# A change to a kernel

A Trainium2 kernel in raw Bass. Each change is traced through the code before it is run; then its result is given, and at the end why.

## The inputs

From the reference program:

~~~python
kernel_name = 'mk_prb_d1_jaxref_r8_ddfff2'
_drawn_inputs = setup_inputs
def setup_inputs(seed: int=0):
    np.random.seed(seed)
    _w = jnp.asarray
    def _L0_attn_setup():
        import jax, jax.numpy as jnp
        import numpy as np
        D_MODEL = 128
        N_HEADS = 16
        HEAD_DIM = D_MODEL // N_HEADS
        ROPE_BASE = 10000.0
        def _rope(q, k):
            S, Dh = (q.shape[1], q.shape[-1])
            inv_freq = 1.0 / ROPE_BASE ** (jnp.arange(0, Dh, 2, dtype=jnp.float32) / Dh)
            t = jnp.arange(S, dtype=jnp.float32)
            freqs = jnp.outer(t, inv_freq)
            emb = jnp.concatenate([freqs, freqs], axis=-1)
            cos = jnp.cos(emb)[None, :, None, :]
            sin = jnp.sin(emb)[None, :, None, :]
            def rotate_half(v):
                v1, v2 = (v[..., :Dh // 2], v[..., Dh // 2:])
                return jnp.concatenate([-v2, v1], axis=-1)
            return (q * cos + rotate_half(q) * sin, k * cos + rotate_half(k) * sin)
        key = jax.random.key(seed)
        ks = jax.random.split(key, 5)
        B, S = (1, 512)
        scale = 1.0 / np.sqrt(D_MODEL)
        x = jax.random.normal(ks[0], (B, S, D_MODEL), dtype=jnp.float32)
        Wq = jax.random.normal(ks[1], (D_MODEL, D_MODEL), dtype=jnp.float32) * scale
        Wk = jax.random.normal(ks[2], (D_MODEL, D_MODEL), dtype=jnp.float32) * scale
        Wv = jax.random.normal(ks[3], (D_MODEL, D_MODEL), dtype=jnp.float32) * scale
        Wo = jax.random.normal(ks[4], (D_MODEL, D_MODEL), dtype=jnp.float32) * scale
        return {'x': x, 'Wq': Wq, 'Wk': Wk, 'Wv': Wv, 'Wo': Wo}
    _L0_attn_in = _L0_attn_setup()
    def _L0_ffn_setup():
        import jax, jax.numpy as jnp
        import numpy as np
        B, N, C, F, E, K = (2, 256, 128, 512, 8, 2)
        key = jax.random.key(seed)
        k = jax.random.split(key, 6)
        xavier1 = float(np.sqrt(6.0 / (C + F)))
        xavier2 = float(np.sqrt(6.0 / (F + C)))
        return {'x': jax.random.normal(k[0], (B, N, C), dtype=jnp.float32), 'router_w': jax.random.normal(k[1], (E, C), dtype=jnp.float32) * 0.01, 'w1': jax.random.uniform(k[2], (E, F, C), dtype=jnp.float32, minval=-xavier1, maxval=xavier1), 'b1': jnp.zeros((E, F), dtype=jnp.float32), 'w2': jax.random.uniform(k[3], (E, C, F), dtype=jnp.float32, minval=-xavier2, maxval=xavier2), 'b2': jnp.zeros((E, C), dtype=jnp.float32)}
    _L0_ffn_in = _L0_ffn_setup()
    _d = {'L0_attn_x': _L0_attn_in['x'], 'L0_attn_Wq': _L0_attn_in['Wq'], 'L0_attn_Wk': _L0_attn_in['Wk'], 'L0_attn_Wv': _L0_attn_in['Wv'], 'L0_attn_Wo': _L0_attn_in['Wo'], 'L0_ffn_router_w': _L0_ffn_in['router_w'], 'L0_ffn_w1': _L0_ffn_in['w1'], 'L0_ffn_b1': _L0_ffn_in['b1'], 'L0_ffn_w2': _L0_ffn_in['w2'], 'L0_ffn_b2': _L0_ffn_in['b2']}
    _x0 = _d['L0_attn_x']
    _d['L0_attn_x'] = jax.random.normal(jax.random.fold_in(jax.random.key(seed), 1), (4, 1024, 128), dtype=_x0.dtype)
    del _x0
    return _d
def setup_inputs(seed=0):
    import zlib
    import numpy as np
    out = dict(_drawn_inputs(seed))
    spreads = {'L0_ffn_b1': (0.0, 0.1), 'L0_ffn_b2': (0.0, 0.1)}
    factors = {}
    for name, (base, spread) in spreads.items():
        noise = np.random.default_rng([zlib.crc32(name.encode()), seed]).standard_normal(out[name].shape)
        drawn = base * np.exp(spread * noise) if base else spread * noise
        out[name] = jnp.asarray(drawn.astype(out[name].dtype))
    for name, factor in factors.items():
        out[name] = (out[name] * factor).astype(out[name].dtype)
    return out
~~~

## The kernel

This version passes the check below. Parts that the changes do not touch are left out, as marked.

~~~python
from contextlib import ExitStack
import concourse.bass as bass
from concourse import mybir
F32 = mybir.dt.float32
BF16 = mybir.dt.bfloat16
F32R = mybir.dt.float32r
I32 = mybir.dt.int32
ACT = mybir.ActivationFunctionType
ALU = mybir.AluOpType
AX_X = mybir.AxisListType.X
P = 128
B, S, C = 4, 1024, 128
T = S // P
NT = B * T
H, DH = 16, 8
HG = 4
G = H // HG
UNITS = B * G
E, F = 8, 512
FC = F // P
HALF = 512
CK = HALF // P
PARTS = 2
KROWS = PARTS * PARTS * DH
KALL = KROWS + 2
HALF_P = P // 2
PAIRS = HG // 2
SCALE = DH ** -0.5
BIG = 1e30
EPS = 1e-5
SLOTS = 2 * B * S
ROUND = P
TILES = SLOTS // P + E
WIDE = F + FC + F
GOT = 8
LAST = UNITS - G
class Steps:
    def __init__(self, eng, sem, base=0):
        self.eng, self.sem, self.base, self.n = eng, sem, base, 0
    def done(self, ins):
        ins.then_inc(self.sem, 1)
        self.n += 1
    def settle(self):
        self.eng.wait_ge(self.sem, self.base + self.n)
def past(n):
    return not (isinstance(n, int) and n == 0)
def more(u, n):
    return not isinstance(u, int) or u + n < UNITS
def all_units(eng, unit, between_first=None, before_last=None):
    for r in range(G):
        unit(r, r)
    if between_first:
        between_first()
    with eng.Fori(1, B - 1) as b:
        for r in range(G):
            unit(b * G + r, r)
    if before_last:
        before_last()
    for r in range(G):
        unit(LAST + r, r)
def all_tiles(eng, tile):
    for r in range(4):
        tile(r, r)
    with eng.Fori(1, TILES // 4 - 1) as i:
        for r in range(4):
            tile(i * 4 + r, r)
    for r in range(4):
        tile(TILES - 4 + r, r)
def more_sequences(b):
    return not isinstance(b, int) or b + 1 < B
def max_items():
    pieces = [[(0, 0, 0), (CK, 1, 1)], [(1, 0, 0), (CK + 1, 1, 1)], [(2, 0, 0)], [(CK + 2, 1, 1)], [(3, 0, 0)],
              [(CK + 3, 1, 1)]] + [[(qb, 0, 2)] for qb in range(CK, T)]
    return [(hp, subs) for subs in pieces for hp in range(PAIRS)]
def piece_width(qb, c):
    return min((qb + 1) * P - c * HALF, HALF)
def attention_steps():
    return [(c, kb, max(0, kb - 4 * c) * P) for c in range(2) for kb in range(4 * c + 4)]
def plan_items(counts, first, turn):
    steps = len(counts)
    plan, n = [[] for _ in range(steps)], 0
    for ahead, places in ((2, range(first, steps)), (1, range(turn))):
        for j in places:
            plan[j] = [(ahead, n + i) for i in range(counts[j])]
            n += counts[j]
    return plan
def block_program(nc, x, w_projs, router, w_experts, b2, rope_t, consts, masks, out,
                  parts_d, zero_rows_d, heads_d, slots_in_d, slots_out_d, sums_d):
    ctx = ExitStack()
    with ctx:
        def sb(name, shape, dt=F32):
            return ctx.enter_context(nc.sbuf_tensor(name, shape, dt))
        def psum(name, shape):
            return ctx.enter_context(nc.psum_tensor(name, shape, F32))
        def sem(name):
            return ctx.enter_context(nc.semaphore(name))
        ITEMS, STEPS = max_items(), attention_steps()
        NI, NS = len(ITEMS), len(STEPS)
        MI = NI + 1
        early = sb("early", [P, E * WIDE])
        x_all = early[:, 0:NT * C].rearrange("p (t c) -> p t c", c=C)
        tq, tk, qr, kr = (early[:, NT * C + i * S:NT * C + (i + 1) * S] for i in range(4))
        xn_all = sb("xn_all", [P, NT, C])
        acc = xn_all
        tiles_s = sb("tiles_s", [P, T, C])
        xn = tiles_s[:]
        staged = sb("staged", [P, 2, WIDE])
        halves = staged[:, 1, 0:6 * NT].rearrange("p (t n) -> p t n", n=6)
        mean_var = staged[:, 1, 6 * NT:8 * NT].rearrange("p (t n) -> p t n", n=2)
        std, rstd = (staged[:, 1, i * NT:(i + 1) * NT] for i in (8, 9))
        xnT = sb("xnT", [P, S])
        q_high = sb("q_high", [P, S])
        k_high = sb("k_high", [P, 3 * HALF])
        tabs = sb("tabs", [P, 2, S])
        cos_s, sin_s = tabs[:, 0, :], tabs[:, 1, :]
        b2_blk = tabs[:].rearrange("p a (t c) -> p (a t) c", c=C)
        w_proj = sb("w_proj", [P, 7, C])
        w_router = sb("w_router", [P, E])
        v_all = sb("v_all", [P, UNITS, T, HG * DH])
        logits = sb("logits", [P, NT, E])
        rt = [staged[:, 0, i * NT * E:(i + 1) * NT * E].rearrange(
            "p (t e) -> p t e", e=E) for i in range(4)]
        rt2 = [staged[:, 1, i * NT * E:(i + 1) * NT * E] for i in range(4)]
        below = xnT[:, 0:TILES * E].rearrange("p (j e) -> p j e", e=E)
        ends = xnT[:, TILES * E:TILES * (E + 1)]
        gates = logits
        share = sb("share", [P, 2, NT])
        r_s = sb("r_s", [P, 4, NT])
        r_e = sb("r_e", [P, 4, E])
        r_i = sb("r_i", [P, 2, E], I32)
        slot = sb("slot", [P, 2, NT], I32)
        expert = sb("expert", [P, TILES], I32)
        NMASK = 3 * P + HALF_P
        NCONST = 3 * P + E + NT * E + TILES
        const_s = sb("const_s", [P, NCONST])
        ident = const_s[:, 0:P]
        sum_rows = const_s[:, 2 * P:3 * P]
        em8 = const_s[:, 3 * P:3 * P + E]
        inner = const_s[:, 3 * P + E:3 * P + E + NT * E]
        starts = const_s[:, 3 * P + E + NT * E:NCONST]
        masks_b = sb("masks_b", [P, NMASK], BF16)
        pick_b = [masks_b[:, i * P:(i + 1) * P] for i in range(2)]
        hide_b = [masks_b[:, 2 * P:3 * P], masks_b[:, 3 * P:3 * P + HALF_P]]
        before_b = sb("before_b", [P, P], BF16)
        ones_b = sb("ones_b", [P, P], BF16)
        chosen_b = rt2[3].bitcast(BF16)[:, 0:NT * E]
        eps_s = sb("eps_s", [P, 1])
        table_s = sb("table_s", [P, 2])
        stacks = [sb(f"stack{i}", [P, 2, PAIRS, S], F32R) for i in range(4)]
        qstk = [[t[g * HALF_P:g * HALF_P + KALL, 0, :, :] for g in range(2)] for t in stacks]
        kstk = [[t[g * HALF_P:g * HALF_P + KALL, 1, :, :] for g in range(2)] for t in stacks]
        probs = [sb(f"probs{i}", [P, HG, HALF]) for i in range(3)]
        masks_s = probs[0][:].rearrange("p h q -> p (h q)")[:, 0:NMASK]
        ones_rows = probs[1][0:2, :, :].rearrange("n h q -> n (h q)")
        zero_rows = probs[2][0:2, :, :].rearrange("n h q -> n (h q)")
        zeros = probs[2][:, 0, 0:C]
        vst = [sb(f"vst{i}", [P, T, HG, 32]) for i in range(2)]
        oraw = [xnT[:, i * HALF:(i + 1) * HALF] for i in range(2)]
        mx = [sb(f"mx{i}", [P, HG, 3, CK]) for i in range(2)]
        mneg = [sb(f"mneg{i}", [P, P]) for i in range(2)]
        mrow = [sb(f"mrow{i}", [2 * HG * T, P]) for i in range(2)]
        gT = tiles_s[:, 6:8, :]
        xt = [tiles_s[:, i, :] for i in range(4)]
        xtT = [tiles_s[:, 4 + i, :] for i in range(2)]
        w_s = [staged[:, i, :] for i in range(2)]
        hid = [q_high[:][:, i * F:(i + 1) * F] for i in range(2)]
        yst = [k_high[:][:, i * C:(i + 1) * C] for i in range(4)]
        got = [k_high[:][:, (4 + i) * C:(5 + i) * C] for i in range(GOT)]
        heads_s = [early[:, 2 * b * S:(2 * b + 1) * S] for b in range(B)]
        over_s = [early[:, (2 * b + 1) * S:(2 * b + 2) * S] for b in range(B)]
        sums_s = tiles_s[:, 0:B, :]
        over_last, heads_last = probs[0][:, 0, :], probs[0][:, 1, :]
        bank = ctx.enter_context(nc.psum_tensor("bank", [P, 8, HALF], F32))
        pair = [bank[:, 2 * i:2 * i + 2, :].rearrange("p a b -> p (a b)") for i in range(4)]
        st = [bank[:, i, :] for i in range(3)]
        pv = bank[:, 3, :]
        ms = [pair[2], pair[3]]
        names = """const_loaded w_loaded tab_loaded eps_ready table_loaded consts_ready pool_step
        ln_halves ln_stats ln_std ln_rstd xn_ready xn_kept xnT_made xnT_ready
        q_made qs_made k_made ks_made q_used qs_used k_used ks_used roped
        q_first k_first q_split k_split ones_loaded zeros_stored masks_loaded v_made v_copied logits_made logits_copied """
        names += """rt_step rt_shifted rt_exped chosen_ready counted gT_made routed
        zeros_ready slots_zeroed scattered """
        names += """scores_made scores_read mneg_ready max_joined
        scoresT_made probs_made diag_seen diag_masked probs_used v_staged heads_copied """
        names += """experts_loaded w1_free w1_staged w2_free w2_staged xT_made xT_ready
        h_made hid_low hid_high y_made y_copied
        acc_loaded b2_zeroed b2_loaded combined sums_loaded sums_inverted att_ready sums_spread over_made
        proj_made out_stored"""
        s = {n: sem(n) for n in names.split()}
        parts_written = [sem(f"{n}_parts_written") for n in "qk"]
        x_loaded = [sem(f"x_loaded{b}") for b in range(B)]
        sums_stored = [sem(f"sums_stored{b}") for b in range(B)]
        xt_loaded = [sem(f"xt_loaded{i}") for i in range(4)]
        y_stored = [sem(f"y_stored{i}") for i in range(4)]
        gathered = [sem(f"gathered{i}") for i in range(GOT)]
        late_loaded = [sem(f"late_loaded{i}") for i in range(B)]
        mrow_stored = [sem(f"mrow_stored{i}") for i in range(2)]
        stack_loaded = [sem(f"stack_loaded{i}") for i in range(4)]
        last_loaded = [sem(f"last_loaded{c}") for c in range(2)]
        heads_stored = [sem(f"heads_stored{i}") for i in range(2)]
        block = ctx.enter_context(nc.Block())
        FIRST, TURN = 8, 7
        LEAD = 2
        TILES_OF_STEP = [2, 2, 2, 1, 2, 2, 2, 0, 2, 2, 2, 1]
        plan = plan_items(TILES_OF_STEP, FIRST, TURN)
        assert sum(map(len, plan)) == NI
        AT_START = 2
        TILES_OF_STEP_0 = [2, 3, 3, 2, 3, 3, 2, 0, 0, 0, 0, 0]
        assert AT_START + sum(TILES_OF_STEP_0[:TURN]) == NI
        plan_0 = [[(1, AT_START + sum(TILES_OF_STEP_0[:j]) + i) for i in range(n)] if j < TURN else plan[j]
                  for j, n in enumerate(TILES_OF_STEP_0)]
        def plan_of(u, j):
            return (plan_0 if isinstance(u, int) and u == 0 else plan)[j]
        HALFWAY = (LAST + 1) * MI + sum(ahead == 2 for step in plan for ahead, _ in step)
        PROJECTS = {(LAST + 3, 2): 0, (LAST + 3, 5): 1, (LAST + 3, 8): 2}
        FINISHES = {(LAST + 2, 11): 0, (LAST + 3, 2): 1, (LAST + 3, 5): 2}
        INVERTS = {4: 0, 5: 1, 7: 2}
        TRANSFERS = [[1, 0, 0, 11, 2, 1, 0, 2]] * 2 + [[1, 0, 0, 12, 2, 1, 0, 2]] + [[1, 0, 0, 9, 2, 0, 0, 0]]
        COMBINES = [[0, 0, 1, 0, 1, 2, 3, 3, 2, 1, 1, 1], [0, 1, 1, 0, 2, 2, 3, 3, 2, 1, 1, 1],
                    [0, 1, 1, 0, 2, 3, 3, 3, 2, 1, 1, 1], [1, 1, 1, 0, 1, 2, 2, 2, 2, 1, 1, 0]]
        assert sum(map(sum, TRANSFERS)) == sum(map(sum, COMBINES)) == 2 * NT
        def share_of(table, r, i):
            before = sum(map(sum, table[:r])) + sum(table[r][:i])
            return range(before, before + table[r][i])
        def st_of(n):
            return st[n % 3]
        def gather_order(n):
            return n // 4 * 2 + n % 2, n // 2 % 2
        @block.sync
        def _(sp):
            def load_x(b):
                sp.dma_start(x_all[:, b * T:(b + 1) * T, :],
                             x[b * S:(b + 1) * S, :].rearrange("(t p) c -> p t c", p=P)).then_inc(x_loaded[b], 16)
            load_x(0)
            sp.dma_start(const_s[:], consts).then_inc(s["const_loaded"], 16)
            sp.dma_start(masks_s, masks).then_inc(s["masks_loaded"], 16)
            sp.dma_start(w_proj[:], w_projs).then_inc(s["w_loaded"], 16)
            sp.dma_start(w_router[:], router).then_inc(s["w_loaded"], 16)
            load_x(1)
            for n in range(2):
                sp.dma_start(tabs[:, n, :], rope_t[n:n + 1, :, :].broadcast_to([H, DH, S])
                             ).then_inc(s["tab_loaded"], 16)
            for b in range(2, B):
                load_x(b)
            def keep_rows(b):
                sp.wait_ge(s["xn_ready"], b + 1)
                sp.dma_start(xn_all[:, b * T:(b + 1) * T, :], xn).then_inc(s["xn_kept"], 16)
            def keep_parts(b):
                for n, (ready, tiles) in enumerate(((s["q_split"], (q_high[:], qr)), (s["k_split"], (k_high[:, 0:S], kr)))):
                    sp.wait_ge(ready, b + 1)
                    for a in range(PARTS):
                        sp.dma_start(parts_d[n, b * G:(b + 1) * G, :, a, :, :].rearrange("g h d s -> (g h) d s"),
                                     tiles[a]).then_inc(parts_written[n], 16)
            def load_ones():
                for t in kstk:
                    for g in range(2):
                        sp.dma_start(t[g][KROWS:KALL, :, :].bitcast(F32).rearrange("n h s -> n (h s)"), ones_rows
                                     ).then_inc(s["ones_loaded"], 16)
            def load_stacks(u, r):
                def rows(n, g, at, part, count):
                    src = parts_d[n, bass.ds(u, 1), :, part:part + count, :, :].rearrange(
                        "o (h g) a d s -> g (o a d) h s", g=2)[g]
                    sp.dma_start((qstk, kstk)[n][r][g][at * DH:(at + count) * DH, :, :].bitcast(F32), src
                                 ).then_inc(stack_loaded[r], 16)
                for g in range(2):
# ... lines 267 to 270 left out
                    rows(1, g, 3, 0, 1)
                    sp.dma_start(qstk[r][g][KROWS:KALL, :, :].bitcast(F32).rearrange("n h s -> n (h s)"), zero_rows_d
                                 ).then_inc(stack_loaded[r], 16)
            def store_max_rows(u, par):
                sp.wait_ge(s["scores_read"], (u + 1) * MI)
                for g in range(2):
                    for n in range(2):
                        row = KROWS + n
                        sp.dma_start(qstk[par][g][row:row + 1, :, :].bitcast(F32).rearrange(
                            "o h (t q) -> o (h t) q", q=P),
                            mrow[par % 2][(2 * g + n) * PAIRS * T:(2 * g + n + 1) * PAIRS * T, :]
                            ).then_inc(mrow_stored[par % 2], 16)
            def store_heads(u, c):
                sp.wait_ge(s["heads_copied"], 2 * u + c + 1)
                for h in range(HG):
                    sp.dma_start(heads_d[bass.ds(u, 1), h, :, c * HALF:(c + 1) * HALF].rearrange("u r q -> (u r) q"),
                                 oraw[c][32 * h:32 * h + DH + 1, :]).then_inc(heads_stored[c], 16)
# ... lines 288 to 318 left out
            def load_sums(b):
                src = heads_d[b * G:(b + 1) * G, :, DH, :].rearrange("g h (k q) -> (g h) k q", q=P)
                sp.dma_start(sums_s[:, b, :], src).then_inc(s["sums_loaded"], 16)
            def store_sums(b):
                sp.wait_ge(s["sums_inverted"], b + 1)
                sp.dma_start(sums_d[b].rearrange("h (k q) -> (h k) q", q=P), sums_s[:, b, :]
                             ).then_inc(sums_stored[b], 16)
            def spread_sums(b):
                sp.wait_ge(sums_stored[b], 16)
                sp.dma_start(over_s[b], sums_d[b].unsqueeze(1).broadcast_to([H, DH, S])).then_inc(late_loaded[b], 16)
                sp.dma_start(heads_s[b], heads_d[b * G:(b + 1) * G, :, 0:DH, :].rearrange("g h d s -> (g h) d s")
                             ).then_inc(late_loaded[b], 16)
            def load_last_sums():
                sp.wait_ge(heads_stored[0], 64 * UNITS)
                sp.wait_ge(heads_stored[1], 64 * (UNITS - 1))
                for to, c, u in ((0, 0, UNITS), (CK * H, 1, UNITS - 1)):
                    src = heads_d[LAST:u, :, DH, c * HALF:(c + 1) * HALF].rearrange("g h (k q) -> (g h) k q", q=P)
                    n = (u - LAST) * HG * CK
                    sp.dma_start(sums_s[to:to + n, B - 1, :], src).then_inc(s["sums_loaded"], 16)
            def spread_last():
                sp.wait_ge(s["sums_inverted"], B)
                for to, c, u in ((0, 0, UNITS), (CK * H, 1, UNITS - 1)):
                    n = (u - LAST) * HG
                    sp.dma_start(sums_d[B - 1, 0:n, c * HALF:(c + 1) * HALF].rearrange("h (k q) -> h k q", q=P),
                                 sums_s[to:to + n * CK, B - 1, :]).then_inc(sums_stored[B - 1], 16)
                sp.wait_ge(sums_stored[B - 1], 32)
                for c, u in ((0, UNITS), (1, UNITS - 1)):
                    n, cols = (u - LAST) * HG, slice(c * HALF, (c + 1) * HALF)
                    sp.dma_start(over_s[B - 1][0:n * DH, cols], sums_d[B - 1, 0:n, cols].unsqueeze(1).broadcast_to(
                        [n, DH, HALF])).then_inc(last_loaded[c], 16)
                    sp.dma_start(heads_s[B - 1][0:n * DH, cols], heads_d[LAST:u, :, 0:DH, cols].rearrange(
                        "g h d s -> (g h) d s")).then_inc(last_loaded[c], 16)
            def store_last(c):
                sp.wait_ge(s["scores_read"], UNITS * MI + B + c)
                sp.wait_ge(s["combined"], 2 * NT)
                t0 = (B - 1) * T + c * CK
                sp.dma_start(out[t0 * P:(t0 + CK) * P, :].rearrange("(t p) c -> p t c", p=P),
                             acc[:, t0:t0 + CK, :]).then_inc(s["out_stored"], 16)
            def store_out(b):
                sp.wait_ge(s["scores_read"], UNITS * MI + b + 1)
                sp.wait_ge(s["combined"], 2 * T * (b + 1))
                sp.dma_start(out[b * S:(b + 1) * S, :].rearrange("(t p) c -> p t c", p=P),
                             acc[:, b * T:(b + 1) * T, :]).then_inc(s["out_stored"], 16)
            def load_acc():
                sp.wait_ge(s["scattered"], 16 * 2 * NT)
                sp.dma_start(acc[:], x.rearrange("(t p) c -> p t c", p=P)).then_inc(s["acc_loaded"], 16)
            def load_tile(j, r):
                sp.dma_start(xt[r], slots_in_d[bass.ds(j * P, P), :]).then_inc(xt_loaded[r], 16)
            def store_tile(j, r):
                sp.wait_ge(s["y_copied"], j + 1)
                sp.dma_start(slots_out_d[bass.ds(j * P, P), :], yst[r]).then_inc(y_stored[r], 16)
            def tile(j, r):
                if past(j):
                    store_tile(j - 1, (r - 1) % 4)
                if not isinstance(j, int) or j + 4 < TILES:
                    sp.wait_ge(s["xT_made"], j + 1)
                    load_tile(j + 4, r)
            def before_tiles():
                load_acc()
                for j in range(4):
                    load_tile(j, j)
            def experts():
                all_tiles(sp, tile)
                store_tile(TILES - 1, (TILES - 1) % 4)
            keep_rows(0)
            for b in range(B):
                if more_sequences(b):
                    keep_rows(b + 1)
                keep_parts(b)
                if b == 1:
                    sp.wait_ge(s["consts_ready"], 1)
                    load_ones()
                    sp.dma_start(zero_rows_d, zero_rows).then_inc(s["zeros_stored"], 16)
                    sp.wait_ge(s["zeros_stored"], 16)
                    for written in parts_written:
                        sp.wait_ge(written, 16 * PARTS)
                if b:
                    load_stacks(b - 1, b - 1)
            sp.wait_ge(s["zeros_ready"], 1)
            sp.dma_start(slots_in_d.rearrange("(j p) c -> p j c", p=P),
                         zeros.unsqueeze(1).broadcast_to([P, TILES, C])).then_inc(s["slots_zeroed"], 16)
            for written in parts_written:
                sp.wait_ge(written, 16 * PARTS * B)
            store_max_rows(0, 0)
            all_units(sp, unit, before_tiles, experts)
            store_out(B - 2)
            for c in range(2):
                store_last(c)
            sp.wait_ge(s["out_stored"], 16 * (B + 1))
        @block.gpsimd
        def _(pool):
            k = Steps(pool, s["pool_step"])
            pool.memset(eps_s[:], EPS).then_inc(s["eps_ready"], 1)
            pool.memset(zeros, 0.0).then_inc(s["zeros_ready"], 1)
            pool.wait_ge(s["zeros_ready"], 1)
            def split(b):
                for n, (used, used2, t, r, first, split_done, high) in enumerate((
                        ("q_used", "qs_used", tq, qr, "q_first", "q_split", q_high[:]),
                        ("k_used", "ks_used", tk, kr, "k_first", "k_split", k_high[:, 0:S]))):
                    pool.wait_ge(s[used], b + 1)
                    pool.wait_ge(s[used2], b + 1)
                    pool.tensor_tensor(r, r, t, ALU.add).then_inc(s["roped"], 1)
                    pool.wait_ge(s["roped"], 2 * b + n + 1)
                    pool.wait_ge(s[first], b + 1)
                    pool.tensor_tensor(r.bitcast(F32R), r, high, ALU.subtract).then_inc(s[split_done], 1)
            pool.wait_ge(s["const_loaded"], 16)
            pool.wait_ge(s["masks_loaded"], 16)
            k.done(pool.tensor_copy(masks_b[:], masks_s))
            k.settle()
            k.done(pool.tensor_copy(before_b[:], const_s[:, P:2 * P]))
            k.settle()
            k.done(pool.memset(ones_b[:], 1.0))
            k.settle()
            k.done(pool.memset(ones_rows, 1.0))
            k.settle()
            k.done(pool.memset(zero_rows, 0.0))
            k.settle()
            for i in range(2):
                k.done(pool.memset(mneg[i][:], 0.0))
                k.settle()
            pool.sem_inc(s["consts_ready"], 1)
            for i in range(2):
                k.done(pool.memset(vst[i][:], 0.0))
                k.settle()
                k.done(pool.memset(vst[i][:, :, :, DH:DH + 1], 1.0))
                k.settle()
            with pool.Fori(0, B) as b:
                split(b)
            pool.wait_ge(s["k_split"], B)
            pool.memset(b2_blk, 0.0).then_inc(s["b2_zeroed"], 1)
            def scatter(n):
                k2, t = divmod(n, NT)
                pool.indirect_dma_start(out=slots_in_d, out_offset=bass.IndirectOffsetOnAxis(
                    ap=slot[:, k2, t:t + 1], axis=0), in_=xn_all[:, t, :], in_offset=None
                    ).then_inc(s["scattered"], 16)
            def gather(n):
                t, k2 = gather_order(n)
                if n >= GOT:
                    pool.wait_ge(s["combined"], n - GOT + 1)
                pool.indirect_dma_start(out=got[n % GOT], out_offset=None, in_=slots_out_d,
                                        in_offset=bass.IndirectOffsetOnAxis(ap=slot[:, k2, t:t + 1], axis=0)
                                        ).then_inc(gathered[n % GOT], 16)
            def stage_v(u, par):
                pool.tensor_copy(vst[par][:, :, :, 0:DH],
                                 v_all[:, bass.ds(u, 1), :, :].rearrange("p o t (h d) -> p (o t) h d", d=DH)
                                 ).then_inc(s["v_staged"], 1)
            def unit(u, r):
                for n, (c, kb, q0) in enumerate(STEPS):
                    if kb >= 4 * c:
                        pool.wait_ge(s["probs_made"], (u * NS + n + 1) * HG)
                        pool.sem_inc(s["diag_seen"], 1)
                        t = probs[n % 3][:, :, q0:q0 + P]
                        pool.affine_select(out=t, in_=t, compare_op=ALU.is_ge, fill=0.0, base=0,
                                           pattern=[[0, HG], [1, P]], channel_multiplier=-1
                                           ).then_inc(s["diag_masked"], 1)
                        d = c * 4 + kb - 4 * c
                        if d == 3 and more(u, 1):
                            if past(u):
                                pool.wait_ge(s["probs_used"], u * NS)
                            stage_v(u + 1, (r + 1) % 2)
                        if isinstance(u, int):
                            for i in share_of(TRANSFERS, r, d):
                                scatter(i) if u < G else gather(i)
            def before_last():
                for r in range(4):
                    pool.wait_ge(y_stored[r], 16 * TILES // 4)
            pool.wait_ge(s["v_copied"], B)
            stage_v(0, 0)
            pool.wait_ge(s["slots_zeroed"], 16)
            pool.wait_ge(s["routed"], 1)
            pool.wait_ge(s["xn_kept"], 16 * B)
            all_units(pool, unit, None, before_last)
        @block.scalar
        def _(act):
            def roots(begin, end):
                act.wait_ge(s["ln_stats"], end)
                t = slice(begin * T, end * T)
                nc.scalar.activation(std[:, t], mean_var[:, t, 1], ACT.Sqrt, bias=eps_s[:]).then_inc(s["ln_std"], 1)
            def turned(b):
                act.wait_ge(s["xnT_made"], b + 1)
                if past(b):
                    act.wait_ge(s["v_made"], b)
                nc.scalar.copy(xnT[:], pair[0]).then_inc(s["xnT_ready"], 1)
            def sequence(b):
                act.wait_ge(s["logits_made"], b + 1)
                nc.scalar.copy(logits[:, bass.ds(b * T, T), :],
                               pair[2][:, 0:T * E].rearrange("p (t e) -> p t e", e=E)).then_inc(s["logits_copied"], 1)
                act.wait_ge(s["v_made"], b + 1)
                nc.scalar.copy(v_all[:, bass.ds(b * G, G), :, :].rearrange("p g t e -> p t g e"),
                               pair[1].rearrange("p (t g e) -> p t g e", t=T, g=G)).then_inc(s["v_copied"], 1)
                if more_sequences(b):
                    turned(b + 1)
                else:
                    act.wait_ge(s["rt_shifted"], 1)
                    nc.scalar.activation(rt[1], rt[0], ACT.Exp).then_inc(s["rt_exped"], 1)
                if past(b):
                    act.wait_ge(parts_written[0], 16 * PARTS * b)
                act.wait_ge(s["roped"], 2 * b + 1)
                nc.scalar.copy(q_high[:].bitcast(F32R), qr).then_inc(s["q_first"], 1)
                if past(b):
                    act.wait_ge(parts_written[1], 16 * PARTS * b)
                act.wait_ge(s["roped"], 2 * b + 2)
                nc.scalar.copy(k_high[:, 0:S].bitcast(F32R), kr).then_inc(s["k_first"], 1)
            act.wait_ge(s["eps_ready"], 1)
            nc.scalar.activation(table_s[:, 0:1], eps_s[:], ACT.Sqrt).then_inc(s["table_loaded"], 1)
            roots(0, 1)
            roots(1, 2)
            turned(0)
            roots(2, B)
            nc.scalar.activation(table_s[:, 1:2], eps_s[:], ACT.Exp).then_inc(s["table_loaded"], 1)
            sequence(0)
            with act.Fori(1, B - 1) as b:
                sequence(b)
            sequence(B - 1)
            def unit(u, begin=0, end=NS):
                for n in range(begin, end):
                    c, kb, q0 = STEPS[n]
                    if n >= 3 or past(u):
                        act.wait_ge(s["probs_used"], u * NS + n - 2)
                    for h in range(HG):
                        at = n * HG + h
                        act.wait_ge(s["scoresT_made"], u * (NS * HG) + at + 1)
                        nc.scalar.activation(probs[n % 3][:, h, q0:HALF], st_of(at)[:, 0:HALF - q0], ACT.Exp,
                                             scale=SCALE).then_inc(s["probs_made"], 1)
            def tile_T(j, r):
                act.wait_ge(s["xT_made"], j + 1)
                nc.scalar.copy(xtT[r % 2], ms[r % 2][:, 2 * P:3 * P]).then_inc(s["xT_ready"], 1)
            def stage_w1(j, r):
                e = act.value_load(expert[0:1, bass.ds(j, 1)], min_val=0, max_val=E - 1)
                if not isinstance(j, int) or j >= 2:
                    act.wait_ge(s["h_made"], 2 * (j - 1))
                    act.wait_ge(s["hid_low"], 2 * (j - 1))
                    act.wait_ge(s["hid_high"], 2 * (j - 1))
                    act.sem_inc(s["w1_free"], 1)
                nc.scalar.copy(w_s[r % 2][:, 0:F + FC], early[:, bass.ds(e * WIDE, F + FC)]).then_inc(s["w1_staged"], 1)
            def tile(j, r):
                if not isinstance(j, int) or j + 1 < TILES:
                    stage_w1(j + 1, r + 1)
                if past(j) and not (isinstance(j, int) and j < 2):
                    act.wait_ge(s["y_made"], j - 1)
                act.wait_ge(s["h_made"], 2 * j + 1)
                act.wait_ge(s["w1_staged"], j + 1)
                for f in range(FC // 2):
                    nc.scalar.activation(hid[r % 2][:, f * P:(f + 1) * P], ms[r % 2][:, f * P:(f + 1) * P], ACT.Relu,
                                         bias=w_s[r % 2][:, F + f:F + f + 1]).then_inc(s["hid_low"], 1)
                if not isinstance(j, int) or j + 1 < TILES:
                    tile_T(j + 1, r + 1)
            def experts():
                act.wait_ge(s["experts_loaded"], 16)
                stage_w1(0, 0)
                tile_T(0, 0)
                all_tiles(act, tile)
            act.wait_ge(s["slots_zeroed"], 16)
            unit(0)
            with act.Fori(1, LAST) as u:
                unit(u)
            unit(LAST, 0, LEAD)
            experts()
            unit(LAST, LEAD)
            with act.Fori(LAST + 1, UNITS) as u:
                unit(u)
        @block.vector
        def _(dve):
            v = nc.vector
            def row_stats(b):
                dve.wait_ge(x_loaded[b], 16)
                for t in range(b * T, (b + 1) * T):
                    last = v.bn_stats(halves[:, t, :], x_all[:, t, :])
                last.then_inc(s["ln_halves"], 1)
                dve.wait_ge(s["ln_halves"], b + 1)
                for t in range(b * T, (b + 1) * T):
                    last = v.bn_aggr(mean_var[:, t, :], halves[:, t, :])
                last.then_inc(s["ln_stats"], 1)
# ... lines 592 to 605 left out
            def cosine(b, made, used, ps, t, n):
                dve.wait_ge(s[made], b + 1)
                if past(b):
                    dve.wait_ge(s["roped"], 2 * b + n - 2)
                v.tensor_tensor(t, ps, cos_s, ALU.mult).then_inc(s[used], 1)
            def sine(b, made, used, written, ps, r):
                dve.wait_ge(s[made], b + 1)
                if past(b):
                    dve.wait_ge(written, 16 * PARTS * b)
                v.tensor_tensor(r, ps, sin_s, ALU.mult).then_inc(s[used], 1)
            def sequence(b):
                cosine(b, "q_made", "q_used", pair[1], tq, 1)
                if more_sequences(b):
                    normalise(b + 1)
                sine(b, "qs_made", "qs_used", parts_written[0], pair[2], qr)
                cosine(b, "k_made", "k_used", pair[3], tk, 2)
                sine(b, "ks_made", "ks_used", parts_written[1], pair[0], kr)
# ... lines 623 to 633 left out
            def wide(t):
                return t.unsqueeze(2).broadcast_to([P, NT, E])
            def step(ins):
                k.done(ins)
                k.settle()
            em = em8.unsqueeze(1).broadcast_to([P, NT, E])
            m0, m1, one1, one2 = rt
            dve.wait_ge(s["logits_copied"], B)
            dve.wait_ge(s["const_loaded"], 16)
            dve.wait_ge(s["xn_ready"], B)
# ... lines 644 to 661 left out
            step(v.reciprocal(r_s[:, 1, :], r_s[:, 0, :]))
            step(v.tensor_tensor(share[:], share[:], r_s[:, 1, :].unsqueeze(1).broadcast_to([P, 2, NT]), ALU.mult))
            step(v.tensor_tensor(gates[:], one1, wide(share[:, 0, :]), ALU.mult))
            step(v.tensor_tensor(m1, one2, wide(share[:, 1, :]), ALU.mult))
            v.tensor_tensor(gates[:], gates[:], m1, ALU.add).then_inc(s["chosen_ready"], 1)
            dve.wait_ge(s["consts_ready"], 1)
            def read_item(u, r, n):
                hp, subs = ITEMS[n]
                qb, c, a = subs[0]
                w = piece_width(qb, c)
                dve.wait_ge(s["scores_made"], u * MI + n + 1)
                src = ms[(r * MI + n) % 2].rearrange("p (g k) -> p g k", g=2)[:, :, 0:len(subs) * w]
                to = mx[r % 2][:, 2 * hp:2 * hp + 2, a:a + len(subs), qb % CK]
                v.tensor_reduce(to, src.rearrange("p g (a k) -> p g a k", k=w), AX_X, ALU.max, negate=True
                                ).then_inc(s["scores_read"], 1)
            def split_max(u, r):
# ... lines 678 to 681 left out
                least = m[:, :, 0:2, :].rearrange("p (h g) a t -> p g h (a t)", g=2)
                neg = mneg[r % 2][:, 0:2 * HG * T].rearrange("p (g n h t) -> p n g h t", g=2, n=2, h=PAIRS)
                for g in range(2):
                    last = v.tensor_copy(neg[:, 0, g, :, :].bitcast(F32R), least[:, g, :, :])
# ... lines 686 to 691 left out
            def copy_rows(u, r):
                dve.wait_ge(s["scores_made"], u * MI + MI)
                dve.wait_ge(s["mneg_ready"], 2 * u + 2)
                if not isinstance(u, int) or u >= 2:
                    dve.wait_ge(mrow_stored[r % 2], 32 * u if r % 2 == 0 else 32 * (u - 1))
                src = ms[(r * MI + NI) % 2][0:2 * HG * T, 0:P]
                v.tensor_copy(mrow[r % 2][:], src).then_inc(s["scores_read"], 1)
            def heads_out(u, c):
                dve.wait_ge(s["probs_used"], u * NS + (4, NS)[c])
                if past(u):
                    dve.wait_ge(heads_stored[c], 64 * u)
                v.tensor_copy(oraw[c], pv).then_inc(s["heads_copied"], 1)
# ... lines 704 to 727 left out
            def combine(n):
                t, k2 = gather_order(n)
                dve.wait_ge(gathered[n % GOT], 16 * (n // GOT + 1))
                dve.wait_ge(s["acc_loaded"], 16)
                if n >= 2:
                    dve.wait_ge(s["combined"], n - 1)
                v.scalar_tensor_tensor(acc[:, t, :], got[n % GOT], share[:, k2, t:t + 1], acc[:, t, :], ALU.mult,
                                       ALU.add).then_inc(s["combined"], 1)
            def invert_sums(b):
                dve.wait_ge(s["sums_loaded"], 16 * (B + 1) if b == B - 1 else 16 * (B - 1))
                rows = slice(0, (2 * H - HG) * CK if b == B - 1 else P)
                v.reciprocal(sums_s[rows, b, :], sums_s[rows, b, :]).then_inc(s["sums_inverted"], 1)
            def finish_heads(b):
                dve.wait_ge(late_loaded[b], 32)
                v.tensor_tensor(heads_s[b], heads_s[b], over_s[b], ALU.mult).then_inc(s["att_ready"], 1)
            def add_projection(b):
                dve.wait_ge(s["proj_made"], b + 1)
                dve.wait_ge(s["combined"], 2 * T * (b + 1))
                a = acc[:, b * T:(b + 1) * T, :].rearrange("p t c -> p (t c)")
                v.tensor_tensor(a, ms[(UNITS * MI + b) % 2], a, ALU.add).then_inc(s["scores_read"], 1)
            def expert_of(j):
                return dve.value_load(expert[0:1, bass.ds(j, 1)], min_val=0, max_val=E - 1)
            def stage_w2(j, r, e):
                if not isinstance(j, int) or j >= 2:
                    dve.wait_ge(s["y_made"], j - 1)
                    dve.sem_inc(s["w2_free"], 1)
                v.tensor_copy(w_s[r % 2][:, F + FC:WIDE], early[:, bass.ds(e * WIDE + (F + FC), F)]
                              ).then_inc(s["w2_staged"], 1)
            def copy_y(j, r):
                dve.wait_ge(s["y_made"], j + 1)
                if not isinstance(j, int) or j >= 4:
                    dve.wait_ge(y_stored[r % 4], 4 * (j - r % 4))
                v.tensor_copy(yst[r % 4], pv[:, 0:C]).then_inc(s["y_copied"], 1)
# ... lines 761 to 776 left out
            def experts():
                dve.wait_ge(s["experts_loaded"], 16)
                stage_w2(0, 0, expert_of(0))
                all_tiles(dve, tile)
                copy_y(TILES - 1, (TILES - 1) % 4)
# ... lines 782 to 802 left out
            step(v.tensor_tensor(upto.rearrange(et, e=E), upto.rearrange(et, e=E),
                                 r_e[:, 2, :].unsqueeze(2).broadcast_to([P, E, NT]), ALU.add))
            place = place.rearrange("p (t e) -> p t e", e=E)
            step(v.tensor_tensor(place, earlier, upto.rearrange("p (e t) -> p t e", e=E), ALU.add))
            for n, one in enumerate((one1, one2)):
                step(v.tensor_tensor(m0, one, place, ALU.mult))
                step(v.reduce_sum(r_s[:, n, :], m0, AX_X))
                step(v.tensor_copy(slot[:, n, :], r_s[:, n, :]))
            dve.wait_ge(s["v_made"], B)
            step(v.tensor_tensor(below, r_e[:, 1, :].unsqueeze(1).broadcast_to([P, TILES, E]),
                                 starts.unsqueeze(2).broadcast_to([P, TILES, E]), ALU.is_le))
            step(v.reduce_sum(ends, below, AX_X))
            step(v.tensor_scalar(expert[:], ends, float(E - 1), None, ALU.min))
# ... lines 816 to 838 left out
        def _(pe):
# ... lines 840 to 842 left out
            def sequence(b):
                pe.wait_ge(s["xn_ready"], b + 1)
                if past(b):
                    pe.wait_ge(s["ks_used"], b)
                for t in range(T):
                    last = nc.tensor.transpose(pair[0][:, t * P:(t + 1) * P], xn[:, t, :], ident)
                last.then_inc(s["xnT_made"], 1)
                pe.wait_ge(s["xnT_ready"], b + 1)
                for w, ps, made, free in ((0, 1, "q_made", "v_copied"), (1, 2, "qs_made", "logits_copied"),
                                          (2, 3, "k_made", "k_used"), (3, 0, "ks_made", None)):
                    if free and past(b):
                        pe.wait_ge(s[free], b)
                    for c in range(2):
                        last = mm(pair[ps][:, c * HALF:(c + 1) * HALF], w_proj[:, w, :],
                                  xnT[:, c * HALF:(c + 1) * HALF], start=True, stop=True)
                    last.then_inc(s[made], 1)
                pe.wait_ge(s["qs_used"], b + 1)
                for t in range(T):
                    last = mm(pair[2][:, t * E:(t + 1) * E], xnT[:, t * P:(t + 1) * P], w_router[:],
                              start=True, stop=True)
                last.then_inc(s["logits_made"], 1)
                pe.wait_ge(s["q_used"], b + 1)
                for t in range(T):
                    last = mm(pair[1][:, t * C:(t + 1) * C], xnT[:, t * P:(t + 1) * P], w_proj[:, 4, :],
                              start=True, stop=True)
                last.then_inc(s["v_made"], 1)
            sequence(0)
            with pe.Fori(1, B) as b:
# ... lines 871 to 882 left out
            def score_item(u, r, n):
# ... lines 884 to 887 left out
                for i, (qb, c, _) in enumerate(subs):
                    w = piece_width(qb, c)
                    diagonal = qb // CK == c
                    for g in range(2):
                        col = g * HALF + i * w
                        last = mm(at[:, col:col + w], qstk[r][g][:, hp, qb * P:(qb + 1) * P],
                                  kstk[r][g][:, hp, c * HALF:c * HALF + w], start=True, stop=not diagonal)
                    if diagonal:
                        for k in range(2):
                            for g in range(2):
                                col = g * HALF + i * w + w - P + k * HALF_P
                                rows = slice(g * HALF_P, (g + 1) * HALF_P)
                                last = mm(at[:, col:col + P - k * HALF_P], pick_b[k][rows, :], hide_b[k][rows, :],
                                          start=False, stop=k == 1)
                last.then_inc(s["scores_made"], 1)
            def turn_max(u, r):
                pe.wait_ge(s["mneg_ready"], 2 * u + 2)
                pe.wait_ge(s["scores_read"], u * MI + NI - 1)
                nc.tensor.transpose(ms[(r * MI + NI) % 2][:, 0:P], mneg[r % 2][:], ident
                                    ).then_inc(s["scores_made"], 1)
            def score(u, r, n, h):
                c, kb, q0 = STEPS[n]
                at = n * HG + h
                if not (isinstance(u, int) and u * NS * HG + at < 3):
                    pe.wait_ge(s["probs_made"], u * (NS * HG) + at - 2)
                hp, g = divmod(h, 2)
                mm(st_of(at)[:, 0:HALF - q0], kstk[r][g][:, hp, kb * P:(kb + 1) * P],
                   qstk[r][g][:, hp, c * HALF + q0:(c + 1) * HALF], start=True, stop=True
                   ).then_inc(s["scoresT_made"], 1)
            def products(u, r, n):
# ... lines 918 to 925 left out
                for h in range(HG):
                    last = mm(pv[32 * h:32 * h + 32, q0:HALF], vst[r % 2][:, kb, h, :], probs[n % 3][:, h, q0:HALF],
                              start=kb == 0, stop=kb == 4 * c + 3)
                last.then_inc(s["probs_used"], 1)
# ... lines 930 to 949 left out
            LOADS = 2 * 6
            def mrow_count(u, r):
                return 32 * (u + 2 - r % 2)
            def stack_count(u, r):
                return (16 * LOADS // 4) * (u - r + 4)
            def hidden(j, r):
                at = ms[r % 2]
                pe.wait_ge(s["xT_ready"], j + 1)
                pe.wait_ge(s["w1_staged"], j + 1)
                for f in range(FC):
                    col = f * P if f < 2 else HALF + (f - 2) * P
                    last = mm(at[:, col:col + P], w_s[r % 2][:, f * P:(f + 1) * P], xtT[r % 2],
                              start=True, stop=True)
                    if f % 2:
                        last.then_inc(s["h_made"], 1)
            def turn_tile(j, r):
                pe.wait_ge(xt_loaded[r % 4], 4 * (j - r % 4) + 16)
                if past(j) and not (isinstance(j, int) and j < 2):
                    pe.wait_ge(s["hid_low"], 2 * (j - 1))
                nc.tensor.transpose(ms[r % 2][:, 2 * P:3 * P], xt[r % 4], ident).then_inc(s["xT_made"], 1)
            def results(j, r):
                pe.wait_ge(s["hid_low"], 2 * (j + 1))
                pe.wait_ge(s["hid_high"], 2 * (j + 1))
                pe.wait_ge(s["w2_staged"], j + 1)
                if past(j):
                    pe.wait_ge(s["y_copied"], j)
                for f in range(FC):
                    last = mm(pv[:, 0:C], hid[r % 2][:, f * P:(f + 1) * P],
                              w_s[r % 2][:, F + FC + f * C:F + FC + (f + 1) * C], start=f == 0, stop=f == FC - 1)
                last.then_inc(s["y_made"], 1)
            def tile(j, r):
                hidden(j, r)
                if not isinstance(j, int) or j + 1 < TILES:
                    turn_tile(j + 1, (r + 1) % 4)
                if past(j):
                    results(j - 1, (r - 1) % 4)
            def experts():
                pe.wait_ge(s["scores_read"], HALFWAY)
                pe.wait_ge(s["heads_copied"], 2 * LAST)
                turn_tile(0, 0)
                all_tiles(pe, tile)
                results(TILES - 1, (TILES - 1) % 4)
                pe.wait_ge(s["y_copied"], TILES)
            def bias_rows(ps, b, c):
                bt = (b % 2) * T + c * CK
                mm(ps, gT[:, b // 2, :], b2_blk[:, bt:bt + CK, :].rearrange("p t c -> p (t c)"),
                   start=True, stop=False)
            def project(b):
# ... lines 998 to 1008 left out
                last.then_inc(s["proj_made"], 1)
            pe.wait_ge(s["v_copied"], B)
            pe.wait_ge(s["logits_copied"], B)
            pe.wait_ge(s["k_used"], B)
            pe.wait_ge(s["ks_used"], B)
            pe.wait_ge(s["consts_ready"], 1)
            pe.wait_ge(s["ones_loaded"], 16 * 8)
            pe.wait_ge(stack_loaded[0], stack_count(0, 0))
            for n in range(NI):
# ... lines 1018 to 1048 left out
def kernel(L0_attn_x, L0_attn_Wq, L0_attn_Wk, L0_attn_Wv, L0_attn_Wo, L0_ffn_router_w, L0_ffn_w1, L0_ffn_b1,
# ... lines 1050 to 1059 left out
    sign = np.where(np.arange(DH) < DH // 2, -1.0, 1.0)[:, None]
    wo_last = np.zeros((HG, 32, C), np.float32)
    wo_last[:, 0:DH] = wo.T[(H - HG) * DH:].reshape(HG, DH, C)
    wo_last = wo_last.reshape(P, C)
    half = np.arange(P) % HALF_P
    consts = np.concatenate([
        np.eye(P), np.triu(np.ones((P, P)), k=1),
        np.arange(P)[:, None] == np.arange(P) // 32 * 32 + DH,
        np.tile(np.arange(E) - E, (P, 1)), np.tile(np.arange(NT) > 0, (P, E)),
        np.tile(np.arange(TILES) * P, (P, 1))], axis=1).astype(np.float32)
    masks = np.concatenate([
        half[:, None] == np.arange(P), half[:, None] + HALF_P == np.arange(P),
        np.where(half[:, None] < np.arange(P), -BIG, 0.0),
        np.where(half[:, None] < np.arange(HALF_P), -BIG, 0.0)], axis=1).astype(np.float32)
    w1 = np.asarray(L0_ffn_w1).transpose(2, 0, 1)
    b1 = np.asarray(L0_ffn_b1).reshape(E, FC, P).transpose(2, 0, 1)
# ... lines 1076 to 1087 left out
    args = [nc.dram_tensor(f"in_{n}", a.shape, mybir.dt.from_np(a.dtype), kind="ExternalInput").ap()
            for n, a in arrays.items()]
    args.append(nc.dram_tensor("out_0", (B * S, C), F32, kind="ExternalOutput").ap())
    args.append(nc.dram_tensor("parts_d", (2, UNITS, HG, PARTS, DH, S), F32, kind="Internal").ap())
    args.append(nc.dram_tensor("zero_rows_d", (2, PAIRS * S), F32, kind="Internal").ap())
    args.append(nc.dram_tensor("heads_d", (UNITS, HG, DH + 1, S), F32, kind="Internal").ap())
    args.append(nc.dram_tensor("slots_in_d", (TILES * P, C), F32, kind="Internal").ap())
    args.append(nc.dram_tensor("slots_out_d", (TILES * P, C), F32, kind="Internal").ap())
    args.append(nc.dram_tensor("sums_d", (B, H, S), F32, kind="Internal").ap())
# ... lines 1097 to 1100 left out
~~~

## The check

Each version is built for the chip and then run in the instruction-level simulator with its race detector on. The run must end, and the outputs must be finite and agree with the reference within bounds. A version can fail by a data race, a semaphore race, a deadlock, NaN or inf, wrong values, a read of memory that it has not written, or a refusal by the build. The simulator fills memory that was never written with NaN and refuses most reads of bytes that still belong to an earlier tile.

## Change 1, to the kernel above

~~~diff
--- before.py
+++ after.py
@@ -147,8 +147,8 @@
         eps_s = sb("eps_s", [P, 1])
         table_s = sb("table_s", [P, 2])
         stacks = [sb(f"stack{i}", [P, 2, PAIRS, S], F32R) for i in range(4)]
-        qstk = [[t[g * HALF_P:g * HALF_P + KALL, 0, :, :] for g in range(2)] for t in stacks]
-        kstk = [[t[g * HALF_P:g * HALF_P + KALL, 1, :, :] for g in range(2)] for t in stacks]
+        qstk = [[t[g * HALF_P:(g + 1) * HALF_P, 0, :, :] for g in range(2)] for t in stacks]
+        kstk = [[t[g * HALF_P:(g + 1) * HALF_P, 1, :, :] for g in range(2)] for t in stacks]
         probs = [sb(f"probs{i}", [P, HG, HALF]) for i in range(3)]
         masks_s = probs[0][:].rearrange("p h q -> p (h q)")[:, 0:NMASK]
         ones_rows = probs[1][0:2, :, :].rearrange("n h q -> n (h q)")
@@ -178,7 +178,7 @@
         names = """const_loaded w_loaded tab_loaded eps_ready table_loaded consts_ready pool_step
         ln_halves ln_stats ln_std ln_rstd xn_ready xn_kept xnT_made xnT_ready
         q_made qs_made k_made ks_made q_used qs_used k_used ks_used roped
-        q_first k_first q_split k_split ones_loaded zeros_stored masks_loaded v_made v_copied logits_made logits_copied """
+        q_first k_first q_split k_split stack_cleared ones_loaded zeros_stored masks_loaded v_made v_copied logits_made logits_copied """
         names += """rt_step rt_shifted rt_exped chosen_ready counted gT_made routed
         zeros_ready slots_zeroed scattered """
         names += """scores_made scores_read mneg_ready max_joined
@@ -387,6 +387,7 @@
                 keep_parts(b)
                 if b == 1:
                     sp.wait_ge(s["consts_ready"], 1)
+                    sp.wait_ge(s["stack_cleared"], len(stacks))
                     load_ones()
                     sp.dma_start(zero_rows_d, zero_rows).then_inc(s["zeros_stored"], 16)
                     sp.wait_ge(s["zeros_stored"], 16)
@@ -519,12 +520,19 @@
                     act.wait_ge(parts_written[1], 16 * PARTS * b)
                 act.wait_ge(s["roped"], 2 * b + 2)
                 nc.scalar.copy(k_high[:, 0:S].bitcast(F32R), kr).then_inc(s["k_first"], 1)
+            def clear_stack(i):
+                nc.scalar.copy(stacks[i][:].rearrange("p a h s -> p (a h s)"),
+                               zeros[:, 0:1].broadcast_to([P, 2 * PAIRS * S])).then_inc(s["stack_cleared"], 1)
             act.wait_ge(s["eps_ready"], 1)
             nc.scalar.activation(table_s[:, 0:1], eps_s[:], ACT.Sqrt).then_inc(s["table_loaded"], 1)
             roots(0, 1)
             roots(1, 2)
+            act.wait_ge(s["zeros_ready"], 1)
+            clear_stack(0)
             turned(0)
             roots(2, B)
+            for i in range(1, len(stacks)):
+                clear_stack(i)
             nc.scalar.activation(table_s[:, 1:2], eps_s[:], ACT.Exp).then_inc(s["table_loaded"], 1)
             sequence(0)
             with act.Fori(1, B - 1) as b:
~~~

### Trace

1. The diff, in order.
- Hunk 1: `qstk` and `kstk` views grow from `KALL` = 34 rows to `HALF_P` = 64 rows in each half of the four `stacks` tensors.
- Hunk 2: a new semaphore `stack_cleared`.
- Hunk 3: the sync queue waits `stack_cleared` >= 4 at `b == 1`, before `load_ones()`.
- Hunk 4: `clear_stack(i)` is defined on ScalarE. It reads `zeros[:, 0:1]`, broadcast to 4096 columns, writes the whole of `stacks[i]` and increments `stack_cleared`. ScalarE waits `zeros_ready` >= 1, clears stack 0, runs `turned(0)` and `roots(2, B)`, then clears stacks 1 to 3.

2. Row arithmetic of the wider views. `KROWS` = 2 * 2 * 8 = 32 and `KALL` = 34. `load_ones` slices `t[g][KROWS:KALL, :, :]`, which is tensor rows 32..33 for g = 0 and 96..97 for g = 1, the same as before. `store_max_rows` writes rows 32 and 33 by index, also unchanged. The `rows` helper ends at (at + count) * 8, and the printed call `rows(1, g, 3, 0, 1)` ends at 32. No printed writer takes its extent from the full view. Four lines of `load_stacks` are left out, but they sit in its loop, right before that call.

3. Matmul shapes. `score` passes `kstk[r][g][:, hp, ...]` and `qstk[r][g][:, hp, ...]`, both now with 64 rows, starting at partition 0 or 64. The contraction dims agree, and the starts lie on a 32 grid. `score_item` uses the same two views together. Rows 34..63 now enter the sum in both operands. Who fills them? Only `clear_stack`, with 0 from `zeros`; 0 * 0 adds nothing. The values hold if the clears land before the reads.

4. Do the clears land before the stack DMAs and the PE reads? At `b == 1` SP waits for 4, and exactly four increments exist (i = 0 and i = 1, 2, 3). `load_ones` and `load_stacks(0, 0)` are issued afterwards. PE waits `ones_loaded` >= 128 and `stack_loaded[0]` before its first score. The 128 is 8 DMAs of 16, all issued after SP's wait, so every clear precedes every PE read. `store_max_rows(0, 0)` comes later on SP as well. This ordering is closed by `sp.wait_ge(s["stack_cleared"], len(stacks))`.

5. Can the new waits form a cycle? ScalarE waits `zeros_ready`, which GpSimd raises near the head of its queue without waiting on ScalarE. `turned(0)` waits `xnT_made`, which needs xn and const data for sequence 0. SP's first `keep_rows(0)`, `keep_rows(1)` and `keep_parts(0)` come before its new wait. `keep_parts(0)` needs `q_split`, which needs `q_first` from ScalarE's `sequence(0)`. By then the four clears have already been issued on ScalarE, and they do not depend on SP's progress. No cycle is visible, although part of the DVE code is left out.

6. Legality and space. The ScalarE copy reads fp32 in SBUF with a step of 0 and writes 2 * 2 * 1024 = 4096 F32R elements per partition in SBUF, under the 64K limit of the Trainium skill's ScalarE page. No SBUF tensor is added. One semaphore is added; the printed names plus lists come to fewer than the 256 on the core, of which some are reserved.

7. Who writes the bytes that `clear_stack` reads? `zeros = probs[2][:, 0, 0:C]`, so column 0 of `zeros` is `probs[2][:, 0, 0]` on all 128 partitions. The first writer is `pool.memset(zeros, 0.0).then_inc(s["zeros_ready"], 1)`, and `act.wait_ge(s["zeros_ready"], 1)` orders the ScalarE reads after it. There is no uninitialised read.

8. Is there a second writer of those bytes during the clears? `zero_rows = probs[2][0:2, :, :]` covers partitions 0 and 1, every column of `probs[2]`, including `probs[2][0:2, 0, 0]`. GpSimd runs `k.done(pool.memset(zero_rows, 0.0))` after copying `masks_b` and `before_b` and memsetting `ones_b` and `ones_rows`. That memset overlaps the operand of all four clears on partitions 0 and 1.

9. What orders the two? GpSimd's waits before the memset are `zeros_ready`, `const_loaded`, `masks_loaded` and its own `pool_step`. None is raised by ScalarE or by anything that follows a clear: the two load semaphores belong to SP's opening DMAs. So the memset is not ordered after any clear. In the other direction, ScalarE before `clear_stack(0)` waits `eps_ready`, `ln_stats` >= 1 and >= 2, and `zeros_ready` >= 1. `zeros_ready` is raised before the memset of `zero_rows`, and it is raised only once. `eps_ready` is earlier still. `ln_stats` comes from DVE `row_stats`, whose printed body waits only on `x_loaded` and `ln_halves`. Nothing there follows `pool_step` or `consts_ready`.

10. Could the later clears be ordered through `turned(0)`? `xnT_made` comes from PE after `xn_ready` >= 1 and possibly an unseen wait in its three omitted opening lines. Even if PE waited `consts_ready` there, that would cover only clears 1 to 3. `clear_stack(0)` comes before `turned(0)` and is untouched by it.

11. How did the older readers of `zeros` and `zero_rows` stay safe? The DMA to `zero_rows_d` and the one to `slots_in_d` are issued by SP after `sp.wait_ge(s["consts_ready"], 1)`, so both follow the second memset. ScalarE has no such wait. The new read is the first that sits between the two memsets unordered.

12. Does equal data excuse it? Both memsets write 0.0, so the output values would be right in either order. The check, however, counts unordered accesses to the same memory, and here one access is a GpSimd write and the other a ScalarE read of partitions 0..1, column 0. The engines are independent processors that synchronise only through semaphores, as the Trainium skill's architecture page states.

13. Remaining place: later writes of `probs[2]` by Exp are on ScalarE itself, long after the clears and behind waits. The DMA loads into rows 0..33 follow the clears by step 4. Nothing else conflicts.

14. Weighing. The widened views, row counts and the wait of 4 hold, and no wrong value follows. The unordered pair is `clear_stack(0)` reading `zeros[:, 0:1]` against `pool.memset(zero_rows, 0.0)`. It exists on every schedule, since no semaphore chain joins them either way. The forecast is a data race on `probs[2]`; the only doubt is how strictly the detector treats a pair that may lie apart in time.

Verdict before the run: it fails with a data race (chance of passing: 8 in 100).

### Result

The version failed with a data race.

~~~text
RaceCondition: Single-core race (core 0)
READ(probs2) without proper synchronization with prior op WRITE(probs2) which is Pool instruction #11, but this READ is only synchronized with Pool instructions through #6.
Prior Instruction I-924 :  PL Memset wait:S[pool_step]>=4 out=[dt.float32@probs2_set:[[2048, 2], [1, 2048]]] mode=Const constant=0  update:S[pool_step]++1
Current Instruction I-1912 : ACT TensorCopy wait:S[zeros_ready]>=1 out=[dt.float32r@stack0_set:[[4096, 128], [1, 4096]]] in=[dt.float32@probs2_set:[[2048, 128], [0, 4096]]]  update:S[stack_cleared]++1
~~~

## Trying a fix

Steps 8 and 9 found this fault: ACT I-1912 is `clear_stack(0)`, Pool I-924 is `pool.memset(zero_rows, 0.0)`, its #11. The wait `zeros_ready` >= 1 covers Pool only through #6; the repair waits for the settled second memset, which `consts_ready` signals.

~~~diff
--- before.py
+++ after.py
@@ -528,5 +528,5 @@
             roots(0, 1)
             roots(1, 2)
-            act.wait_ge(s["zeros_ready"], 1)
+            act.wait_ge(s["consts_ready"], 1)
             clear_stack(0)
             turned(0)
~~~

GpSimd raises `consts_ready` once, after settling both memsets of `probs[2]`, so all four clears follow them. Its path there needs only `const_loaded`, `masks_loaded` and its own steps, never ScalarE, so no cycle arises. The remaining risk is a second fault behind the first, such as one in left-out stack loads or in the 64-row matmuls; the printed `stack_cleared` and `ones_loaded` waits order those accesses, which makes a pass likely. Chance of passing: 88 in 100.

The patched version passed the check.

The run confirms that waiting for `consts_ready` closes the reported pair and that no second fault was hidden; the patched version was not run on a chip. It cures the race and keeps the whole change. Beyond what the cure needs, the clears follow only the two `mneg` memsets; GpSimd's two load waits, its constant copies and its earlier memsets already come before the memset of `zero_rows`. No other printed place needs mending.

## Why change 1 failed

The deciding rule comes from the message: a read must be synchronised with every prior overlapping write, so a count raised after the first of two writes says nothing of the second. Before the change, the printed readers of `zeros` and `zero_rows` were DMAs that SP issues after waiting for `consts_ready`.

By the code, a chip is not harmed by this pair. Column 0 holds 0.0 from the first memset, and the second rewrites it with 0.0. Not run on a chip.

The trace in hindsight. The forecast was right. Steps 8 and 9 decided it, and the message confirms the pair.

Step 9 rests partly on unseen lines, since the caller of `row_stats` is left out; the message settles that doubt. Step 10 guesses at the omitted PE opening, but rightly notes that `clear_stack(0)` comes earlier. Step 5 also rests on unseen DVE lines; the patched version keeps the clears, makes ScalarE wait for a later GpSimd signal, and ran to the end. Its statement that the clears do not depend on SP's progress is false: ScalarE's `ln_stats` waits before them need the `x` loads that SP issues. SP issues those loads ahead of its new wait, so they close no cycle. Step 13 passes over GpSimd's `affine_select`, which also writes `probs[2]`; its wait for `probs_made` puts it after the clears, so the step's conclusion stands. Step 14's doubt about the detector's strictness is settled by the message. Step 12's view that values stay right agrees with the code.

To carry over. When a change adds a reader of a shared buffer, list every view that aliases its bytes and every write through them, and check that each such write is ordered either before the read or after it, even if all of them write the same value.
